# A change to a kernel

A Trainium2 kernel in raw Bass. Each change is traced through the code before it is run; then its result is given, and at the end why.

## The inputs

The reference program's inputs, by name, type and shape:

~~~text
x: float32 [16, 128, 512]
ctx_512: float32 [16, 128, 128]
L0_xattn_q_norm_w: float32 [512]
L0_xattn_k_norm_w: float32 [128]
L0_xattn_w_out: float32 [512, 512]
L0_ffn_w_up_q: int32 [2048, 512]
L0_ffn_w_up_scale: float32 [2048, 8]
L0_ffn_b_up: float32 [2048]
L0_ffn_w_up_lora_a: float32 [512, 16]
L0_ffn_w_up_lora_b: float32 [16, 2048]
L0_ffn_w_down_q: int32 [512, 2048]
L0_ffn_w_down_scale: float32 [512, 32]
L0_ffn_b_down: float32 [512]
L0_ffn_w_down_lora_a: float32 [2048, 16]
L0_ffn_w_down_lora_b: float32 [16, 512]
~~~

## The kernel

This version passes the check below. Parts that the changes do not touch are left out, as marked.

~~~python
from contextlib import ExitStack
import concourse.bass as bass
import numpy as np
from concourse import mybir
F32 = mybir.dt.float32
F32R = mybir.dt.float32r
F16 = mybir.dt.float16
I32 = mybir.dt.int32
ALU = mybir.AluOpType
ACT = mybir.ActivationFunctionType
AXX = mybir.AxisListType.X
P = 128
EPS = 1e-5
SCALE_STEPS = 17
XN_SCALE = 1024.0
W_TOP, A_TOP, X2_TOP = 2.0 ** 13, 2.0 ** 10, 2.0 ** 14
BIG = 1e30
BPB = 4
SLOTS = 32
BASE = (0, 5, 11, 17)
R_STATS, R_CENTRE, R_ROPE = 0, 1, 2
R_KTURN, R_QTURN = 2, 3
R_SCORES = (4, 5, 6, 7)
R_EXP = (5, 6, 7, 8)
R_PROBS = (6, 7, 8, 9)
# ... lines 26 to 32 stand in the diff
    CK = ctx.shape[2]
    HD, NG = 32, 4
    NN = C // HD // NG
    H = wuq.shape[0]
    R = wua.shape[1]
    KC, HC = C // P, H // P
    NBLK = B // BPB
    QB = 64
    SC = float(np.float32(1.0) / np.sqrt(np.float32(HD)))
    assert T == P and CK == P and NBLK == 4 and HC == 16 and KC == 4 and NN == 4
    with ExitStack() as es:
        def sb(name, shape, dt=F32):
            return es.enter_context(nc.sbuf_tensor(name, shape, dt))
        def sem(name):
            return es.enter_context(nc.semaphore(name))
        wu_hi, wu_lo = sb("wu_hi", [P, KC, H], F16), sb("wu_lo", [P, KC, H], F16)
        wd_hi, wd_lo = sb("wd_hi", [P, HC, C], F16), sb("wd_lo", [P, HC, C], F16)
        wo_hi, wo_lo = sb("wo_hi", [P, NN, C], F32R), sb("wo_lo", [P, NN, C], F32R)
# ... lines 51 to 58 left out
        wo_raw = low_area[:, 0:2048].rearrange("p (j c) -> p j c", c=C)
        a_nat = low_area[:, 3072:3072 + (KC + HC) * R]
        a_parts = (low_area[:, 3392:3392 + (KC + HC) * R * 3 // 2].bitcast(F16)
# ... lines 62 to 64 left out
        qw_bc, kw_bc = high_area[:, 2368:2368 + C], high_area[:, 2880:2880 + CK]
        relu = sb("relu", [P, 2, BPB * P])
        R3 = 3 * R
        b_up_in, b_dn_in = high_area[0:R3, 0:H], sb("b_dn_in", [R3, C])
        b_up3 = low_area[0:R3, 2048:3072].bitcast(F16)
        a_dn3 = relu[0:R3].rearrange("p a b -> p (a b)").bitcast(F16)
        a_up3, b_dn3 = sb("a_up3", [R3, C], F16), sb("b_dn3", [R3, C], F16)
# ... lines 72 to 75 left out
        cw, sw = sb("cw", [P, C]), sb("sw", [P, C])
        cwk, swk = sb("cwk", [P, CK]), sb("swk", [P, CK])
        tabs = sb("tabs", [P, 2 * P + 2 * HD])
        ident, mask = tabs[:, 0:P], tabs[:, P:2 * P]
        cos_s, sin_s = tabs[:, 2 * P:2 * P + HD], tabs[:, 2 * P + HD:]
# ... lines 81 to 90 left out
        b_nat = sb("b_nat", [HC, P])
# ... lines 92 to 102 left out
        s_up, s_dn = sb("s_up", [P, HC, C // QB]), sb("s_dn", [P, KC, H // QB])
        b_up = sb("b_up", [P, HC])
        tops, tops_all = sb("tops", [P, 8]), sb("tops_all", [P, 8])
        tmp = sb("tmp", [P, 16])
        kap = sb("kap", [P, 8])
        su, sd = sb("su", [P, 1]), sb("sd", [P, 1])
        def bank(name):
            return es.enter_context(nc.psum_tensor(name, [P, 512], F32))
        ff = [bank("ff0"), bank("ff1")]
        sbk = [bank("sb0"), bank("sb1")]
        tb = [bank("tb0"), bank("tb1")]
        pvb = bank("pvb")
        prb = bank("prb")
        norm_w_in = sem("norm_w_in")
        consts_in, scales_in, wout_in = sem("consts_in"), sem("scales_in"), sem("wout_in")
# ... lines 118 to 122 left out
        y_free = [sem(f"y_free{i}") for i in range(BPB)]
        tops_zero, tops_ready, tops_reduced = sem("tops_zero"), sem("tops_ready"), sem("tops_reduced")
        scale_steps, scales_ready = sem("scale_steps"), sem("scales_ready")
        tables_ready, pool_consts, diag_zero = sem("tables_ready"), sem("pool_consts"), sem("diag_zero")
        bias_scaled = sem("bias_scaled")
        a_high, a_low, b_high, b_low = sem("a_high"), sem("a_low"), sem("b_high"), sem("b_low")
        ident_cast, b_turned = sem("ident_cast"), sem("b_turned")
        a_turned, a_copied = sem("a_turned"), sem("a_copied")
        wo_ordered = sem("wo_ordered")
        wo_turned, wo_high, wo_low = sem("wo_turned"), sem("wo_high"), sem("wo_low")
# ... lines 133 to 152 left out
        wo_nat = y
        def after(eng, s, value):
            if not isinstance(value, int) or value > 0:
                eng.wait_ge(s, value)
        def halves(v, swap):
            v = v.rearrange("p (h s d) -> p h s d", s=2, d=HD // 2)
            return v[:, :, ::-1, :] if swap else v
        def scale_of(t):
            g, j = divmod(t, 4)
            v = s_up[:, t, :] if g < 4 else s_dn[:, j, 8 * (g - 4):8 * (g - 4) + 8]
            return v.unsqueeze(2).broadcast_to([P, 8, QB])
# ... lines 164 to 169 stand in the diff
        def _(sp):
            def load_batch(A, c):
                after(sp, x1_ready, 4 * A - 3 + c)
                sp.dma_start(xt[:, c, :], x[4 * A + c]).then_inc(x_in[c], 16)
                after(sp, heads_out, 4 * A - 3 + c)
                sp.dma_start(kvt[:, c, :], ctx[4 * A + c]).then_inc(kv_in[c], 16)
            def load_group(g):
                if g >= 4:
# ... lines 178 to 196 stand in the diff
            load_batch(0, 3)
            for g in range(4, 8):
                load_group(g)
            with sp.Fori(0, NBLK - 1) as i:
                for c in range(BPB):
                    load_batch(i + 1, c)
        @block.gpsimd
        def _(pool):
            pool.dma_start(b_up_flat, wub.rearrange("r (a c) -> (r a) c", a=P // R)).then_inc(b_flat_in, 16)
# ... lines 206 to 220 stand in the diff
                pool.wait_ge(wq_in[g % 4], 16 * (g // 4 + 1))
                pool.tensor_scalar(v, vi, -7.5, 1.0, ALU.add, ALU.mult).then_inc(deq_g1, 1)
                pool.wait_ge(deq_g1, t // 2 + 1)
# ... lines 224 to 230 stand in the diff
                    p = c % 2
                    if r in R_PROBS:
                        m = r - R_PROBS[0]
                        pool.wait_ge(inv_sums, 4 * (n - 1) + m + 1)
# ... lines 235 to 240 stand in the diff
                    p = c % 2
                    if r == R_STATS:
                        pool.wait_ge(kv_in[c], 16 * A + 16)
                        kv = kvt[:, c, :]
                        after(pool, k_turned, n - 1)
                        pool.tensor_tensor(k_cos[:], kv, cwk[:], ALU.mult).then_inc(k_parts, 1)
                        pool.tensor_tensor(halves(k_sin[:], False), halves(kv, True), halves(swk[:], False),
                                           ALU.mult).then_inc(k_parts, 1)
                        pool.wait_ge(k_parts, 2 * n)
                        pool.tensor_tensor(k_sum[:], k_cos[:], k_sin[:], ALU.add).then_inc(k_summed, 1)
                        pool.wait_ge(norm_args, 2 * n)
                        pool.tensor_tensor(inv[:, p, :], arg[:, p, :], minus_half[:], ALU.pow).then_inc(norms, 1)
                        pool.wait_ge(norms, n)
                        pool.wait_ge(k_summed, n)
                        pool.tensor_tensor(k[:], k_sum[:], inv[:, p, 1:2].broadcast_to([P, CK]), ALU.mult).then_inc(k_ready, 1)
                    if r == R_CENTRE:
                        pool.wait_ge(x_centred, n)
                        pool.tensor_tensor(t_cos[:], xc[:], cw[:], ALU.mult).then_inc(q_cos, 1)
                    if r == R_PROJ:
                        pool.wait_ge(arg2_ready, n)
                        pool.tensor_tensor(inv2[:, p:p + 1], arg2[:, p:p + 1], minus_half[:, 0:1],
                                           ALU.pow).then_inc(norm2, 1)
            def residual(F, c):
# ... lines 264 to 284 stand in the diff
        @block.scalar
        def _(act):
            act.dma_start(tabs[:], tabs_d).then_inc(consts_in, 16)
            act.dma_start(a_nat[:, 0:KC * R].rearrange("p (c r) -> p c r", r=R),
                          wua.rearrange("(c p) r -> p c r", p=P)).then_inc(scales_in, 16)
            act.dma_start(a_nat[:, KC * R:].rearrange("p (c r) -> p c r", r=R),
                          wda.rearrange("(c p) r -> p c r", p=P)).then_inc(scales_in, 16)
            act.dma_start(b_nat[:], bu.rearrange("(c p) -> c p", p=P)).then_inc(scales_in, 16)
            def order_wout():
                act.wait_ge(wout_in, 16)
                for j in range(KC):
                    act.activation(wo_nat[:, j, :].rearrange("p (n g d) -> p n g d", g=NG, d=HD),
                                   wo_raw[:, j, :].rearrange("p (g n d) -> p n g d", g=NG, d=HD),
# ... lines 298 to 313 stand in the diff
                    act.wait_ge(a_turned, i + 1)
                    act.activation(dst, ff[i % 2][0:R3, :].bitcast(F16)[:, 0:n], ACT.Copy).then_inc(a_copied, 1)
            def weights(s):
                act.wait_ge(w_turned, s + 1)
                dst = wu_hi[:, s % 4, 512 * (s // 4):512 * (s // 4) + 512] if s < 16 else wd_hi[:, s - 16, :]
                act.activation(dst, ff[s % 2][:], ACT.Copy).then_inc(w_high, 1)
            def attention(A, s):
                for c in range(BPB):
                    r = s - BASE[c]
                    n = 4 * A + c + 1
                    p = c % 2
                    if r == R_STATS:
                        act.wait_ge(kv_in[c], 16 * A + 16)
                        act.activation(sq_junk[:], kvt[:, c, :], ACT.Square, accum_out=ssq[:, p:p + 1]).then_inc(ctx_sq, 1)
                    if r == R_KTURN:
                        act.wait_ge(k_turned, n)
                        if isinstance(A, int) and c == 0:
                            act.wait_ge(diag_zero, 2)
                        for g in range(NG):
                            d = slice(HD * g, HD * g + HD)
                            last = act.activation(kD_hi[d, g, :], pvb[d, 0:P], ACT.Copy)
                        last.then_inc(k_high, 1)
                    if r == R_QTURN:
                        act.wait_ge(q_turned, n)
                        act.activation(qT_hi[:].rearrange("p n t -> p (n t)"), prb[:], ACT.Copy).then_inc(q_high, 1)
                    if r in R_PT:
                        m = r - R_PT[0]
                        act.wait_ge(probs_turned, 4 * (n - 1) + m + 1)
                        act.activation(prT[:, :, m, :], tb[m % 2][:].rearrange("p (g t) -> p g t", g=NG),
                                       ACT.Copy).then_inc(probsT, 1)
                    if r == R_PV:
                        act.wait_ge(heads_out, n)
                        act.activation(oT_hi[:].rearrange("p n t -> p (n t)"), pvb[:], ACT.Copy).then_inc(o_high, 1)
                    if s == TURN2[c]:
                        act.wait_ge(xn2_turned, n)
                        act.activation(xnT_hi[:, :, P * c:P * c + P], prb[:].rearrange("p (k t) -> p k t", k=KC),
                                       ACT.Copy, scale=XN_SCALE).then_inc(xn_high, 1)
                for c in range(BPB):
                    r = s - BASE[c]
                    n = 4 * A + c + 1
                    p = c % 2
                    if r in R_EXP:
                        m = r - R_EXP[0]
                        act.wait_ge(row_max, 4 * (n - 1) + m + 1)
                        for g in range(NG):
                            j = 4 * m + g
                            last = act.activation(pr[:, m, g, :], pr[:, m, g, :], ACT.Exp,
                                                  bias=nmax[:, p, j:j + 1], scale=-1.0,
                                                  accum_out=rsum[:, p, j:j + 1])
                        last.then_inc(exps, 1)
            def hidden(F, h):
# ... lines 365 to 367 left out
                act.activation(relu[:, h % 2, :], ff[h % 2][:], ACT.Relu, bias=b_up[:, h:h + 1],
                               scale=su[:]).then_inc(relu_done, 1)
                act.wait_ge(relu_done, 16 * F + h + 1)
                act.activation(x2_hi[:, h, :], relu[:, h % 2, :], ACT.Copy).then_inc(x2_high, 1)
            def store(F, t):
                act.wait_ge(down_read, 4 * F + 4 + t + 1)
                act.dma_start(out_v[4 * F + t], y[:, t, :]).then_inc(y_free[t], 16)
            def feed_forward(F, s):
                if 1 <= s <= 16:
                    hidden(F, s - 1)
                if s in (20, 24, 28):
                    store(F, (s - 20) // 4)
            for s in range(SLOTS + LAG + 1):
                if s > LAG:
                    weights(s - LAG - 1)
                if s < SLOTS:
                    attention(0, s)
# ... lines 385 to 397 stand in the diff
                    feed_forward(i, s)
                    attention(i + 1, s)
                store(i, 3)
            for s in range(SLOTS):
                feed_forward(NBLK - 1, s)
            store(NBLK - 1, 3)
            for t in range(BPB):
                act.wait_ge(y_free[t], 16 * NBLK + 16)
        @block.tensor
        def _(pe):
            def turn(dst, src, **kw):
                return pe.matmul(dst, src, ident[0:src.shape[0], 0:src.shape[0]], is_transpose=True, **kw)
            def wout_turn(m):
                if m == 0:
                    pe.wait_ge(consts_in, 16)
                    pe.wait_ge(wo_ordered, KC)
# ... lines 414 to 429 stand in the diff
                                            a_parts[:, b].rearrange("p k r -> p (k r)"), ident16[:])
                    last.then_inc(a_turned, 1)
            def weights(s):
                if s < 2:
                    pe.wait_ge(a_copied, 3)
                elif s < 30:
                    pe.wait_ge(w_low, s - 1)
# ... lines 437 to 452 stand in the diff
                for t in range(4):
                    last = turn(ff[s % 2][:, P * t:P * t + P], stage[:, g % 4, t, P * j:P * j + P],
                                start=False, stop=(t == 3), skip_group_check=True)
                last.then_inc(w_turned, 1)
            def attention(A, s):
                for c in range(BPB):
                    r = s - BASE[c]
                    n = 4 * A + c + 1
                    if r == R_KTURN:
                        pe.wait_ge(k_ready, n)
                        if isinstance(A, int) and c == 0:
                            pe.wait_ge(consts_in, 16)
                        after(pe, o_low, 4 * A + before(PV_AT, s))
                        turn(pvb[:, 0:P], k[:], start=True, stop=True).then_inc(k_turned, 1)
                    if r == R_QTURN:
                        pe.wait_ge(q_ready, n)
                        after(pe, x1_ready, 4 * A + before(PROJ_AT, s))
                        after(pe, xn_low, 4 * A + before(TURN2, s))
                        for m in range(NN):
                            last = turn(prb[:, P * m:P * m + P], q[:, P * m:P * m + P], start=True, stop=True)
                        last.then_inc(q_turned, 1)
                    if r in R_SCORES:
                        m = r - R_SCORES[0]
# ... lines 476 to 481 stand in the diff
                            last = pe.matmul(sbk[m % 2][:], a[:, m, :], b[:].rearrange("p g t -> p (g t)"),
                                             start=(i == 0), stop=(i == 2))
                        last.then_inc(scores, 1)
# ... lines 485 to 492 stand in the diff
                        last.then_inc(probs_turned, 1)
                    if r == R_PV:
                        pe.wait_ge(probsT, 4 * n)
                        after(pe, o_low, n - 1)
                        for g in range(NG):
                            d = slice(HD * g, HD * g + HD)
                            last = pe.matmul(pvb[d, :], kvt[:, c, d], prT[:, g].rearrange("p n t -> p (n t)"),
                                             start=True, stop=True)
                        last.then_inc(heads_out, 1)
                    if r == R_PROJ:
                        pe.wait_ge(o_low, n)
                        after(pe, x1_ready, n - 1)
                        after(pe, xn_low, 4 * A + before(TURN2, s))
                        if isinstance(A, int) and c == 0:
                            pe.wait_ge(wo_low, NN)
                        terms = ((oT_hi, wo_hi), (oT_lo, wo_hi), (oT_hi, wo_lo))
                        for i, (a, b) in enumerate(terms):
                            for m in range(NN):
                                last = pe.matmul(prb[:], a[:, m, :], b[:, m, :],
                                                 start=(i == 0 and m == 0), stop=(i == 2 and m == NN - 1))
                        last.then_inc(projected, 1)
                    if s == TURN2[c]:
# ... lines 515 to 517 left out
                        for m in range(KC):
                            last = turn(prb[:, P * m:P * m + P], xn2[:, c % 2, P * m:P * m + P], start=True, stop=True)
                        last.then_inc(xn2_turned, 1)
            def feed_forward(F, s):
                if s < HC:
# ... lines 523 to 529 left out
                    for m in range(KC):
                        for i, (a, b) in enumerate(terms):
                            last = pe.matmul(ff[s % 2][:], a[:, m, P * s:P * s + P], b[:, m, :],
                                             start=(m == 0 and i == 0), stop=(m == KC - 1 and i == 2))
                    last.then_inc(up_done, 1)
                else:
                    t, part = divmod(s - HC, 4)
# ... lines 537 to 542 left out
                    for h in range(4 * part, 4 * part + 4):
                        if t == 0:
                            pe.wait_ge(x2_low, 16 * F + h + 1)
                        for i, (a, b) in enumerate(terms):
                            last = pe.matmul(ff[t % 2][:], a[:, h, P * t:P * t + P], b[:, h, :],
                                             start=(h == 0 and i == 0), stop=(h == HC - 1 and i == 2))
                    if part == 3:
                        last.then_inc(down_done, 1)
# ... lines 551 to 562 stand in the diff
            pe.wait_ge(w_low, 28)
            pe.wait_ge(down_read, 4)
            with pe.Fori(0, NBLK - 1) as i:
                for s in range(SLOTS):
                    attention(i + 1, s)
                    feed_forward(i, s)
            for s in range(SLOTS):
                feed_forward(NBLK - 1, s)
# ... lines 571 to 580 stand in the diff
                dve.wait_ge(scales_in, 16 * 5)
                dve.wait_ge(b_flat_in, 16 * 2)
                for j, v in enumerate((s_up[:].rearrange("p a b -> p (a b)"), s_dn[:].rearrange("p a b -> p (a b)"),
                                       a_nat[:, 0:KC * R], a_nat[:, KC * R:], b_up_flat, b_dn_flat, b_nat[:])):
                    dve.tensor_reduce(tops[0:v.shape[0], j:j + 1], v, AXX, ALU.max,
                                      apply_absolute_value=True).then_inc(tops_ready, 1)
# ... lines 587 to 629 stand in the diff
                dve.wait_ge(wq_in[g % 4], 16 * (g // 4 + 1))
                dve.scalar_tensor_tensor(stage[:, g % 4, j, :].rearrange("p (b c) -> p b c", c=QB),
                                         stage_i[:, g % 4, j, :].rearrange("p (b c) -> p b c", c=QB), -7.5,
                                         scale_of(t), ALU.add, ALU.mult).then_inc(deq_v, 1)
            def weights(s):
                dve.wait_ge(w_high, s + 1)
                cols = slice(512 * (s // 4), 512 * (s // 4) + 512)
# ... lines 637 to 643 stand in the diff
                    p = c % 2
                    if r in R_PROBS:
# ... lines 646 to 651 stand in the diff
                    p = c % 2
                    if r == R_STATS:
                        dve.wait_ge(x_in[c], 16 * A + 16)
                        dve.bn_stats(stats[:, p, :], xt[:, c, :]).then_inc(x_stats, 1)
                    if r == R_CENTRE:
                        dve.wait_ge(norms, n)
                        after(dve, q_cos, n - 1)
                        dve.tensor_scalar(xc[:], xt[:, c, :], mv[:, p, 0:1], inv[:, p, 0:1],
                                          ALU.subtract, ALU.mult).then_inc(x_centred, 1)
                        dve.wait_ge(x_centred, n)
                        dve.tensor_tensor(halves(t_sin[:], False), halves(xc[:], True), halves(sw[:], False),
                                          ALU.mult).then_inc(q_sin, 1)
                    if r == R_ROPE:
                        dve.wait_ge(q_cos, n)
                        dve.wait_ge(q_sin, n)
                        after(dve, q_turned, n - 1)
                        dve.tensor_tensor(q[:].rearrange("p (n g d) -> p g n d", g=NG, d=HD),
# ... lines 669 to 674 stand in the diff
                        dve.scalar_tensor_tensor(pr[:, m], sbk[m % 2][:].rearrange("p (g t) -> p g t", g=NG), -SC,
                                                 mask.unsqueeze(1).broadcast_to([P, NG, P]),
                                                 ALU.mult, ALU.add).then_inc(masked, 1)
                        dve.wait_ge(masked, 4 * (n - 1) + m + 1)
                        dve.tensor_reduce(nmax[:, p, 4 * m:4 * m + 4], pr[:, m], AXX, ALU.min).then_inc(row_max, 1)
            def attention_late(A, s):
                for c in range(BPB):
                    r = s - BASE[c]
                    n = 4 * A + c + 1
                    p = c % 2
                    if r == R_STATS:
                        dve.wait_ge(ctx_sq, n)
                        dve.wait_ge(x_stats, n)
                        dve.tensor_scalar(arg[:, p, 1:2], ssq[:, p:p + 1], 1.0 / CK, EPS,
                                          ALU.mult, ALU.add).then_inc(norm_args, 1)
                        dve.bn_aggr(mv[:, p, :], stats[:, p, :]).then_inc(x_moments, 1)
                        dve.wait_ge(x_moments, n)
                        dve.tensor_scalar(arg[:, p, 0:1], mv[:, p, 1:2], 1.0 + EPS, EPS * EPS,
                                          ALU.mult, ALU.add).then_inc(norm_args, 1)
                    if r == R_KTURN:
# ... lines 695 to 697 left out
                        for g in range(NG):
                            d = slice(HD * g, HD * g + HD)
                            last = dve.tensor_tensor(kD_lo[d, g, :], pvb[d, 0:P], kD_hi[d, g, :].bitcast(F32),
# ... lines 701 to 712 left out
                    if r == R_PROJ:
# ... lines 714 to 722 left out
                        dve.tensor_scalar(arg2[:, p:p + 1], mv2[:, p, 1:2], EPS, None, ALU.add).then_inc(arg2_ready, 1)
                    if r == R_NORM2:
                        dve.wait_ge(norm2, n)
                        after(dve, xn2_turned, n - 2)
                        dve.tensor_scalar(xn2[:, p, :], x1[:, c, :], mv2[:, p, 0:1], inv2[:, p:p + 1],
                                          ALU.subtract, ALU.mult).then_inc(xn2_ready, 1)
                    if s == TURN2[c]:
                        dve.wait_ge(xn_high, n)
                        dve.scalar_tensor_tensor(xnT_lo[:, :, P * c:P * c + P], prb[:].rearrange("p (k t) -> p k t", k=KC),
                                                 XN_SCALE, xnT_hi[:, :, P * c:P * c + P],
                                                 ALU.mult, ALU.subtract).then_inc(xn_low, 1)
            def result(F, t):
                dve.wait_ge(down_done, 4 * F + t + 1)
                dve.wait_ge(y_base, 4 * F + t + 1)
                dve.scalar_tensor_tensor(y[:, t, :], ff[t % 2][:], sd[:], y[:, t, :],
                                         ALU.mult, ALU.add).then_inc(down_read, 1)
            def x2_lows(F, s):
                if 1 <= s <= 16:
# ... lines 741 to 767 stand in the diff
                result(i, 3)
            for s in range(SLOTS):
# ... lines 770 to 776 left out
def shape_tables(T=128, HD=32, theta=10000.0):
    f = np.float32
    inv_freq = f(1.0) / np.power(f(theta), np.arange(0, HD, 2, dtype=f) / f(HD)).astype(f)
# ... lines 780 to 799 left out
~~~

## The check

Each version is built for the chip and then run in the instruction-level simulator with its race detector on. The run must end, and the outputs must be finite and agree with the reference within bounds. A version can fail by a data race, a semaphore race, a deadlock, NaN or inf, wrong values, a read of memory that it has not written, or a refusal by the build. The simulator fills memory that was never written with NaN and refuses most reads of bytes that still belong to an earlier tile. The race detector takes semaphore waits and drains, with what follows from them, as order. Queue order serves between TensorE's matmuls and transposes, except in the row-tile case below; on another engine it does not order a compute instruction's write after an earlier compute instruction's read, whatever the distance. It also counts as data races, when nothing orders them, two engines on one PSUM bank and 32-partition quadrant, reads included; two matmuls from different row tiles of one tiling mode into one bank and quadrant; and two Pool instructions in which different Q7 cores both read or both write the same 16 partitions, the cores being counted from each operand's start partition. A wait on an engine's compute instruction covers its earlier compute instructions. Most reads of SBUF or PSUM bytes last written under another tensor's name are refused, padding included.

## Change 1, to the kernel above

~~~diff
--- before.py
+++ after.py
@@ -26,7 +26,9 @@
 R_PT = (7, 8, 9, 10)
 R_PV, R_PROJ, R_NORM2 = 11, 12, 13
 TURN2 = (16, 19, 25, 31)
-LAG = 6
+DEQ_LEAD = 5
+WOUT_AT = 3
+LAG = 3
 def build(nc, x, ctx, qw, kw, wo, wuq, wus, bu, wua, wub, wdq, wds, bd, wda, wdb,
           tabs_d, out):
     B, T, C = x.shape
@@ -164,6 +166,11 @@
         block = es.enter_context(nc.Block())
         def before(slots, s, itself=False):
             return sum(v < s or (itself and v == s) for v in slots)
+        b_pieces = ((b_up3[:, 0:512], b_up_in[:, 0:512], 4), (b_up3[:, 512:], b_up_in[:, 512:], 4),
+                    (b_dn3[:], b_dn_in[:], 5))
+        def tiles_to_dequantise(s):
+            t = s - LAG + DEQ_LEAD
+            return range(DEQ_LEAD - LAG + 2) if s == 1 else range(t, t + 1) if 1 < s and t < SLOTS else ()
         PV_AT = tuple(v + R_PV for v in BASE)
         PROJ_AT = tuple(v + R_PROJ for v in BASE)
         @block.sync
@@ -178,19 +185,19 @@
                     after(sp, w_turned, 4 * (g - 3))
                 src = wuq_v[g] if g < 4 else wdq_v[g - 4]
                 sp.dma_start(stage_i[:, g % 4], src).then_inc(wq_in[g % 4], 16)
+            sp.dma_start(s_up[:], wus.rearrange("(c p) b -> p c b", p=P)).then_inc(scales_in, 16)
+            sp.dma_start(s_dn[:], wds.rearrange("(c p) b -> p c b", p=P)).then_inc(scales_in, 16)
             load_batch(0, 0)
-            for src, dst in ((qw, qw_bc), (kw, kw_bc)):
+            for src, dst in ((kw, kw_bc), (qw, qw_bc)):
                 n = src.shape[0]
                 sp.dma_start(dst, src.rearrange("(a n) -> a n", a=1).broadcast_to([P, n])).then_inc(norm_w_in, 16)
-            sp.dma_start(s_up[:], wus.rearrange("(c p) b -> p c b", p=P)).then_inc(scales_in, 16)
-            sp.dma_start(s_dn[:], wds.rearrange("(c p) b -> p c b", p=P)).then_inc(scales_in, 16)
-            sp.dma_start(wo_raw, wo.rearrange("(j p) c -> p j c", p=P)).then_inc(wout_in, 16)
+            load_group(0)
             load_batch(0, 1)
-            load_group(0)
             for i in range(3):
                 sp.dma_start(b_up_in[R * i:R * i + R], wub).then_inc(b_in, 16)
                 sp.dma_start(b_dn_in[R * i:R * i + R], wdb).then_inc(b_in, 16)
             load_group(1)
+            sp.dma_start(wo_raw, wo.rearrange("(j p) c -> p j c", p=P)).then_inc(wout_in, 16)
             load_batch(0, 2)
             load_group(2)
             load_group(3)
@@ -206,15 +213,12 @@
             pool.dma_start(b_dn_flat, wdb.rearrange("r (a c) -> (r a) c", a=P // R)).then_inc(b_flat_in, 16)
             pool.dma_start(bd_bc[:], bd.rearrange("(a n) -> a n", a=1).broadcast_to([P, C])).then_inc(down_bias_in, 16)
             pool.memset(minus_half[:], -0.5).then_inc(pool_consts, 1)
-            pool.wait_ge(norm_w_in, 16 * 2)
-            pool.wait_ge(consts_in, 16)
-            for dst, w, tab, swap in ((cwk, kw_bc, cos_s, False), (swk, kw_bc, sin_s, True),
-                                      (cw, qw_bc, cos_s, False), (sw, qw_bc, sin_s, True)):
-                n = w.shape[1] // HD
-                pool.tensor_tensor(halves(dst[:], False), halves(w, swap),
-                                   tab.rearrange("p (s d) -> p s d", s=2).unsqueeze(1).broadcast_to([P, n, 2, HD // 2]),
-                                   ALU.mult).then_inc(tables_ready, 1)
-            pool.wait_ge(tables_ready, 4)
+            def rotary_tables(*tables):
+                for dst, w, tab, swap in tables:
+                    n = w.shape[1] // HD
+                    pool.tensor_tensor(halves(dst[:], False), halves(w, swap),
+                                       tab.rearrange("p (s d) -> p s d", s=2).unsqueeze(1).broadcast_to([P, n, 2, HD // 2]),
+                                       ALU.mult).then_inc(tables_ready, 1)
             def dequant(t):
                 g, j = divmod(t, 4)
                 v, vi = stage[:, g % 4, j, :], stage_i[:, g % 4, j, :]
@@ -224,7 +228,7 @@
                 pool.wait_ge(scales_ready, 2)
                 pool.tensor_tensor(v.rearrange("p (b c) -> p b c", c=QB), v.rearrange("p (b c) -> p b c", c=QB),
                                    scale_of(t), ALU.mult).then_inc(deq_g, 1)
-            def attention(A, s):
+            def probabilities(A, s):
                 for c in range(BPB):
                     r = s - BASE[c]
                     n = 4 * A + c + 1
@@ -235,6 +239,7 @@
                         pool.tensor_tensor(pr[:, m], pr[:, m],
                                            rinv[:, p, 4 * m:4 * m + 4].unsqueeze(2).broadcast_to([P, NG, P]),
                                            ALU.mult).then_inc(probs, 1)
+            def attention(A, s):
                 for c in range(BPB):
                     r = s - BASE[c]
                     n = 4 * A + c + 1
@@ -264,21 +269,29 @@
                 pool.wait_ge(x1_ready, 4 * F + c + 1)
                 pool.wait_ge(y_free[c], 16 * F + 16)
                 pool.tensor_tensor(y[:, c, :], x1[:, c, :], bd_bc[:], ALU.add).then_inc(y_base, 1)
+            pool.wait_ge(norm_w_in, 16 * 2)
+            pool.wait_ge(consts_in, 16)
+            rotary_tables((cwk, kw_bc, cos_s, False), (swk, kw_bc, sin_s, True))
+            pool.wait_ge(tables_ready, 2)
             attention(0, 0)
+            pool.wait_ge(tops_ready, 7)
+            pool.partition_all_reduce(tops_all[:], tops[:], P, bass.bass_isa.ReduceOp.max).then_inc(tops_reduced, 1)
+            rotary_tables((cw, qw_bc, cos_s, False), (sw, qw_bc, sin_s, True))
             for t in (kD_hi, kD_lo):
                 pool.memset(t[:].bitcast(F32), 0.0).then_inc(diag_zero, 1)
-            pool.wait_ge(tops_ready, 7)
-            pool.partition_all_reduce(tops_all[:], tops[:], P, bass.bass_isa.ReduceOp.max).then_inc(tops_reduced, 1)
+            pool.wait_ge(tables_ready, 4)
             for s in range(1, SLOTS + LAG):
+                probabilities(0, s)
+                for t in tiles_to_dequantise(s):
+                    if t % 2:
+                        dequant(t)
                 attention(0, s)
-                t = s - LAG + 4
-                if 0 <= t < SLOTS and t % 2:
-                    dequant(t)
             pool.wait_ge(down_bias_in, 16)
             with pool.Fori(0, NBLK - 1) as i:
                 for s in range(SLOTS):
                     if s < BPB:
                         residual(i, s)
+                    probabilities(i + 1, s)
                     attention(i + 1, s)
             for c in range(BPB):
                 residual(NBLK - 1, c)
@@ -298,16 +311,17 @@
                                    ACT.Copy).then_inc(wo_ordered, 1)
             def wout_high(m):
                 act.wait_ge(wo_turned, m + 1)
-                act.activation(wo_hi[:, m, :], ff[m % 2][:], ACT.Copy).then_inc(wo_high, 1)
+                act.activation(wo_hi[:, m, :], tb[m % 2][:], ACT.Copy).then_inc(wo_high, 1)
             def lora_high():
                 act.wait_ge(scale_steps, SCALE_STEPS)
-                for i in (0, 2):
-                    for cols, chunks, kx in ((slice(0, KC * R), slice(0, KC), 2), (slice(KC * R, None), slice(KC, None), 3)):
-                        act.activation(a_parts[:, chunks, i, :], a_nat[:, cols].rearrange("p (c r) -> p c r", r=R),
-                                       ACT.Identity, scale=kap[:, kx:kx + 1]).then_inc(a_high, 1)
+                for cols, chunks, kx in ((slice(0, KC * R), slice(0, KC), 2), (slice(KC * R, None), slice(KC, None), 3)):
+                    src = a_nat[:, cols].rearrange("p (c r) -> p c r", r=R)
+                    act.activation(a_parts[:, chunks, 0:3:2, :],
+                                   src.unsqueeze(2).broadcast_to([P, src.shape[1], 2, R]),
+                                   ACT.Identity, scale=kap[:, kx:kx + 1]).then_inc(a_high, 1)
                 act.wait_ge(b_in, 16 * 6)
-                act.activation(b_up3, b_up_in, ACT.Identity, scale=kap[0:R3, 4:5]).then_inc(b_high, 1)
-                act.activation(b_dn3[:], b_dn_in[:], ACT.Identity, scale=kap[0:R3, 5:6]).then_inc(b_high, 1)
+                for dst, src, kx in b_pieces:
+                    act.activation(dst, src, ACT.Identity, scale=kap[0:R3, kx:kx + 1]).then_inc(b_high, 1)
             def lora_copy():
                 for i, dst in enumerate((a_up3[:], a_dn3[:, 0:1024], a_dn3[:, 1024:2048])):
                     n = 1024 if i else 512
@@ -385,13 +399,13 @@
                 if s == 0:
                     act.wait_ge(consts_in, 16)
                     act.activation(ident16[:], ident, ACT.Copy).then_inc(ident_cast, 1)
+                if s == 1:
+                    lora_high()
+                if s == 2:
+                    lora_copy()
                     order_wout()
-                if 1 <= s <= NN:
-                    wout_high(s - 1)
-                if s == LAG - 3:
-                    lora_high()
-                if s == LAG - 1:
-                    lora_copy()
+                if WOUT_AT < s <= WOUT_AT + NN:
+                    wout_high(s - WOUT_AT - 1)
             act.wait_ge(bias_scaled, 1)
             with act.Fori(0, NBLK - 1) as i:
                 for s in range(SLOTS):
@@ -414,16 +428,14 @@
                 if m >= 2:
                     pe.wait_ge(wo_low, m - 1)
                 for j in range(KC):
-                    last = turn(ff[m % 2][:, P * j:P * j + P], wo_nat[:, j, P * m:P * m + P], start=True, stop=True)
+                    last = turn(tb[m % 2][:, P * j:P * j + P], wo_nat[:, j, P * m:P * m + P], start=True, stop=True)
                 last.then_inc(wo_turned, 1)
             def lora_turn():
                 pe.wait_ge(ident_cast, 1)
-                pe.wait_ge(a_high, 4)
+                pe.wait_ge(a_high, 2)
                 pe.wait_ge(a_low, 2)
                 for i, chunks in enumerate((range(0, 4), range(4, 12), range(12, 20))):
-                    if i < 2:
-                        pe.wait_ge(wo_low, i + 3)
-                    else:
+                    if i == 2:
                         pe.wait_ge(a_copied, 1)
                     for j, b in enumerate(chunks):
                         last = pe.transpose(ff[i % 2][0:R3, 64 * j:64 * j + 64].bitcast(F16),
@@ -437,16 +449,16 @@
                 else:
                     pe.wait_ge(down_read, s - 29)
                 g, j = divmod(s, 4)
-                if s == 0:
-                    pe.wait_ge(b_high, 2)
-                    pe.wait_ge(b_low, 2)
+                if s in (0, 4):
+                    pe.wait_ge(b_high, 1 if s == 0 else 3)
+                    pe.wait_ge(b_low, 1 if s == 0 else 3)
                 if s < 16:
                     a, b = a_up3[:, P * j:P * j + P], b_up3[:, 512 * g:512 * g + 512]
                 else:
                     a, b = a_dn3[:, P * (s - 16):P * (s - 16) + P], b_dn3[:]
                 lora = pe.matmul(ff[s % 2][:], a, b, start=True, stop=False, skip_group_check=True)
-                if s < BPB:
-                    lora.then_inc(y_free[s], 16)
+                if 8 <= s < 8 + BPB:
+                    lora.then_inc(y_free[s - 8], 16)
                 if j == 0:
                     pe.wait_ge(deq_v, 2 * g + 2)
                     pe.wait_ge(deq_g, 2 * g + 2)
@@ -476,6 +488,8 @@
                         if m == 0:
                             pe.wait_ge(q_low, n)
                             pe.wait_ge(k_low, n)
+                            if isinstance(A, int) and c == 0:
+                                pe.wait_ge(bias_scaled, 1)
                         after(pe, masked, 4 * (n - 1) + m - 1)
                         terms = ((qT_hi, kD_hi), (qT_lo, kD_hi), (qT_hi, kD_lo))
                         for i, (a, b) in enumerate(terms):
@@ -485,8 +499,8 @@
                     if r in R_PT:
                         m = r - R_PT[0]
                         pe.wait_ge(probs, 4 * (n - 1) + m + 1)
-                        if isinstance(A, int) and c == 0 and m == 0:
-                            pe.wait_ge(bias_scaled, 1)
+                        if isinstance(A, int) and c == 0 and m < 2:
+                            pe.wait_ge(wo_low, NN - 1 + m)
                         after(pe, probsT, 4 * (n - 1) + m - 1)
                         for g in range(NG):
                             last = turn(tb[m % 2][:, P * g:P * g + P], pr[:, m, g, :], start=True, stop=True)
@@ -551,12 +565,12 @@
             for s in range(SLOTS + LAG):
                 if s < SLOTS:
                     attention(0, s)
-                if s < NN:
-                    wout_turn(s)
-                if s == 2:
+                if WOUT_AT <= s < WOUT_AT + NN:
+                    wout_turn(s - WOUT_AT)
+                if s == 1:
                     pe.wait_ge(scales_in, 16 * 5)
-                    turn(tb[0][:, 0:HC], b_nat[:], start=True, stop=True).then_inc(b_turned, 1)
-                if s == LAG - 2:
+                    turn(sbk[0][:, 0:HC], b_nat[:], start=True, stop=True).then_inc(b_turned, 1)
+                if s == 1:
                     lora_turn()
                 if s >= LAG:
                     weights(s - LAG)
@@ -571,10 +585,11 @@
         @block.vector
         def _(dve):
             step = [0]
-            def link(ins):
+            def link(ins, wait=True):
                 step[0] += 1
                 ins.then_inc(scale_steps, 1)
-                dve.wait_ge(scale_steps, step[0])
+                if wait:
+                    dve.wait_ge(scale_steps, step[0])
             def find_tops():
                 dve.memset(tops[:], 0.0).then_inc(tops_zero, 1)
                 dve.wait_ge(tops_zero, 1)
@@ -587,43 +602,42 @@
             def find_scales():
                 dve.wait_ge(tops_reduced, 1)
                 lora, deq, wtop, wpow, ytop, atop, apow = (tmp[:, 2 * i:2 * i + 2] for i in range(7))
-                link(dve.tensor_tensor(lora, tops_all[:, 2:4], tops_all[:, 4:6], ALU.mult))
-                link(dve.tensor_scalar(deq, tops_all[:, 0:2], 7.5, 1e-30, ALU.mult, ALU.add))
+                link(dve.tensor_tensor(lora, tops_all[:, 2:4], tops_all[:, 4:6], ALU.mult), wait=False)
+                link(dve.tensor_scalar(deq, tops_all[:, 0:2], 7.5, 1e-30, ALU.mult, ALU.add), wait=False)
                 link(dve.tensor_scalar(atop, tops_all[:, 2:4], 1e-30, None, ALU.add))
                 link(dve.scalar_tensor_tensor(wtop, lora, float(R), deq, ALU.mult, ALU.add))
                 link(dve.scalar_tensor_tensor(ytop[:, 0:1], wtop[:, 0:1], float(C), tops_all[:, 6:7], ALU.mult, ALU.add))
-                for dst, src in ((wpow, wtop), (apow, atop), (ytop[:, 1:2], ytop[:, 0:1])):
-                    link(dve.tensor_scalar(dst.bitcast(I32), src.bitcast(I32), 0x7F800000, None, ALU.bitwise_and))
-                link(dve.reciprocal(kap[:, 0:2], wpow))
-                link(dve.reciprocal(kap[:, 2:4], apow))
+                for dst, src, wait in ((wpow, wtop, False), (apow, atop, False), (ytop[:, 1:2], ytop[:, 0:1], True)):
+                    link(dve.tensor_scalar(dst.bitcast(I32), src.bitcast(I32), 0x7F800000, None, ALU.bitwise_and), wait)
+                link(dve.reciprocal(kap[:, 0:2], wpow), wait=False)
+                link(dve.reciprocal(kap[:, 2:4], apow), wait=False)
                 link(dve.reciprocal(kap[:, 6:7], ytop[:, 1:2]))
-                link(dve.tensor_scalar(kap[:, 0:2], kap[:, 0:2], W_TOP, None, ALU.mult))
-                link(dve.tensor_scalar(kap[:, 2:4], kap[:, 2:4], A_TOP, None, ALU.mult))
+                link(dve.tensor_scalar(kap[:, 0:2], kap[:, 0:2], W_TOP, None, ALU.mult), wait=False)
+                link(dve.tensor_scalar(kap[:, 2:4], kap[:, 2:4], A_TOP, None, ALU.mult), wait=False)
                 link(dve.tensor_scalar(kap[:, 6:7], kap[:, 6:7], X2_TOP, None, ALU.mult))
-                link(dve.scalar_tensor_tensor(kap[:, 4:6], kap[:, 0:2], 1.0 / A_TOP, apow, ALU.mult, ALU.mult))
-                link(dve.tensor_scalar(su[:], wpow[:, 0:1], kap[:, 6:7], 1.0 / (W_TOP * XN_SCALE), ALU.mult, ALU.mult))
-                link(dve.tensor_scalar(sd[:], wpow[:, 1:2], ytop[:, 1:2], 1.0 / (W_TOP * X2_TOP), ALU.mult, ALU.mult))
+                link(dve.scalar_tensor_tensor(kap[:, 4:6], kap[:, 0:2], 1.0 / A_TOP, apow, ALU.mult, ALU.mult), wait=False)
+                link(dve.tensor_scalar(su[:], wpow[:, 0:1], kap[:, 6:7], 1.0 / (W_TOP * XN_SCALE), ALU.mult, ALU.mult), wait=False)
+                link(dve.tensor_scalar(sd[:], wpow[:, 1:2], ytop[:, 1:2], 1.0 / (W_TOP * X2_TOP), ALU.mult, ALU.mult), wait=False)
                 for v, kx in ((s_up[:], kap[:, 0:1]), (s_dn[:], kap[:, 1:2])):
                     dve.tensor_scalar(v, v, kx, None, ALU.mult).then_inc(scales_ready, 1)
                 assert step[0] == SCALE_STEPS
                 dve.wait_ge(b_turned, 1)
-                dve.tensor_scalar(b_up[:], tb[0][:, 0:HC], kap[:, 6:7], None, ALU.mult).then_inc(bias_scaled, 1)
+                dve.tensor_scalar(b_up[:], sbk[0][:, 0:HC], kap[:, 6:7], None, ALU.mult).then_inc(bias_scaled, 1)
                 dve.wait_ge(scales_ready, 2)
             def lora_low():
-                dve.wait_ge(a_high, 4)
+                dve.wait_ge(a_high, 2)
                 for cols, chunks, kx in ((slice(0, KC * R), slice(0, KC), 2), (slice(KC * R, None), slice(KC, None), 3)):
                     dve.scalar_tensor_tensor(a_parts[:, chunks, 1, :], a_nat[:, cols].rearrange("p (c r) -> p c r", r=R),
                                              kap[:, kx:kx + 1], a_parts[:, chunks, 0, :],
                                              ALU.mult, ALU.subtract).then_inc(a_low, 1)
-                dve.wait_ge(b_high, 2)
                 rows = slice(2 * R, R3)
-                dve.scalar_tensor_tensor(b_up3[rows], b_up_in[rows], kap[rows, 4:5], b_up3[rows],
-                                         ALU.mult, ALU.subtract).then_inc(b_low, 1)
-                dve.scalar_tensor_tensor(b_dn3[rows], b_dn_in[rows], kap[rows, 5:6], b_dn3[rows],
-                                         ALU.mult, ALU.subtract).then_inc(b_low, 1)
+                for i, (dst, src, kx) in enumerate(b_pieces):
+                    dve.wait_ge(b_high, i + 1)
+                    dve.scalar_tensor_tensor(dst[rows], src[rows], kap[rows, kx:kx + 1], dst[rows],
+                                             ALU.mult, ALU.subtract).then_inc(b_low, 1)
             def wout_low(m):
                 dve.wait_ge(wo_high, m + 1)
-                dve.tensor_tensor(wo_lo[:, m, :], ff[m % 2][:], wo_hi[:, m, :].bitcast(F32),
+                dve.tensor_tensor(wo_lo[:, m, :], tb[m % 2][:], wo_hi[:, m, :].bitcast(F32),
                                   ALU.subtract).then_inc(wo_low, 1)
             def dequant(t):
                 g, j = divmod(t, 4)
@@ -637,7 +651,7 @@
                 hi, lo = ((wu_hi[:, s % 4, cols], wu_lo[:, s % 4, cols]) if s < 16 else
                           (wd_hi[:, s - 16, :], wd_lo[:, s - 16, :]))
                 dve.tensor_tensor(lo, ff[s % 2][:], hi, ALU.subtract).then_inc(w_low if s < 28 else down_read, 1)
-            def attention_early(A, s):
+            def inverse_sums(A, s):
                 for c in range(BPB):
                     r = s - BASE[c]
                     n = 4 * A + c + 1
@@ -646,6 +660,7 @@
                         m = r - R_PROBS[0]
                         dve.wait_ge(exps, 4 * (n - 1) + m + 1)
                         dve.reciprocal(rinv[:, p, 4 * m:4 * m + 4], rsum[:, p, 4 * m:4 * m + 4]).then_inc(inv_sums, 1)
+            def attention_early(A, s):
                 for c in range(BPB):
                     r = s - BASE[c]
                     n = 4 * A + c + 1
@@ -669,6 +684,10 @@
                                           t_cos[:].rearrange("p (g n d) -> p g n d", g=NG, d=HD),
                                           t_sin[:].rearrange("p (g n d) -> p g n d", g=NG, d=HD),
                                           ALU.add).then_inc(q_ready, 1)
+                for c in range(BPB):
+                    r = s - BASE[c]
+                    n = 4 * A + c + 1
+                    p = c % 2
                     if r in R_SCORES:
                         m = r - R_SCORES[0]
                         dve.wait_ge(scores, 4 * (n - 1) + m + 1)
@@ -741,27 +760,30 @@
                     h = s - 1
                     dve.wait_ge(x2_high, 16 * F + h + 1)
                     dve.tensor_tensor(x2_lo[:, h, :], relu[:, h % 2, :], x2_hi[:, h, :], ALU.subtract).then_inc(x2_low, 1)
-            for s in range(SLOTS + LAG + 1):
+            for s in range(SLOTS + LAG + 2):
+                if s < SLOTS:
+                    inverse_sums(0, s)
+                if s == 1:
+                    find_scales()
+                if s > LAG + 1:
+                    weights(s - LAG - 2)
+                for t in tiles_to_dequantise(s):
+                    if t % 2 == 0:
+                        dequant(t)
                 if s < SLOTS:
                     attention_early(0, s)
                     attention_late(0, s)
                 if s == 0:
                     find_tops()
-                if 1 <= s <= NN:
-                    wout_low(s - 1)
-                if s == LAG - 4:
-                    find_scales()
-                if s == LAG - 3:
+                if s == 1:
                     lora_low()
-                t = s - LAG + 4
-                if 0 <= t < SLOTS and t % 2 == 0:
-                    dequant(t)
-                if s > LAG:
-                    weights(s - LAG - 1)
+                if WOUT_AT < s <= WOUT_AT + NN:
+                    wout_low(s - WOUT_AT - 1)
             with dve.Fori(0, NBLK - 1) as i:
                 for s in range(SLOTS):
                     if s in (20, 24, 28):
                         result(i, (s - 20) // 4)
+                    inverse_sums(i + 1, s)
                     attention_early(i + 1, s)
                     x2_lows(i, s)
                     attention_late(i + 1, s)
~~~

### Trace

**Step 1. The hunks in order.**
- Constants: `LAG` goes from 6 to 3; `DEQ_LEAD = 5` and `WOUT_AT = 3` are new.
- Helpers: `b_pieces` (three pieces over `b_up3`, `b_dn3`) and `tiles_to_dequantise(s)`.
- SP: load order changes for `s_up`, `s_dn`, the norm weights, group 0 and `wo_raw`.
- Pool: the four rotary tables become `rotary_tables`. `cwk`/`swk` are built before `attention(0, 0)`; `cw`/`sw` after it and after `partition_all_reduce`. `probabilities` is split off and the dequant is moved.
- ACT: `wout_high` reads `tb`; `a_high` now counts 2, `b_high` 3; the setup slots move.
- PE: `wout_turn` writes `tb`; the bias turn writes `sbk[0]`; `lora_turn` runs at s=1; the `y_free` increments move to tiles 8..11; `bias_scaled` and `wo_low` waits move.
- DVE: `link(wait=False)`, bias read from `sbk[0]`, three `b_low` pieces, `inverse_sums` split, loop body reordered.

**Step 2. Tile coverage.** For s=1, `range(5 - 3 + 2)` gives 0..3. For s=2, t=4; for s=29, t=31; for s=30, t=32 yields nothing. All 32 tiles occur once, even ones on DVE, odd ones on Pool. PE `weights(s)` runs at slot s+3. At g=4 it needs `deq_v` 10, reached with tile 18 at DVE slot 16, while PE is at slot 19. Groups 4 and up wait for `w_turned` 4, which PE reaches in slot 6, ahead of slot 14. The loop ends are 35 for PE, 36 for ACT and 37 for DVE, so tile 31 is reached on each (31+3, 31+4, 31+5).

**Step 3. Does `link(wait=False)` leave a stale read?** Steps 1 and 2 are covered by the wait for 3, then 4 and 5 wait singly. Steps 6 and 7 are covered by the wait for 8, the reciprocals 9 and 10 by 11, the multiplies 12 and 13 by 14. Steps 15, 16 and 17 write `kap[:, 4:6]`, `su` and `sd`. The next reader on ACT waits `scale_steps` 17; DVE's own later readers follow `dve.wait_ge(scales_ready, 2)`, which is raised by later DVE instructions. The Trainium skill's VectorE page says that the DRAIN does not make a same-engine read-after-write safe, so these waits are required; each dependent read has one. The total is 3+1+1+3+3+3+3 = 17.

**Step 4. Banks.** `wout_turn(m)` uses tb0, tb1, tb0, tb1 in slots 3..6. For m=2 it waits `wo_low` 1 and for m=3 `wo_low` 2, each set by the previous reader of that bank, itself after `wo_high`. `R_PT` of c=0 starts at s=7 on tb0 with `wo_low` 3 (m=0..2 read) and at s=8 on tb1 with `wo_low` 4. The bias turn in `sbk[0]` is read by the `b_up` instruction, and the first score at s=4 waits `bias_scaled` 1. `lora_turn` writes fresh ff0 and ff1, then ff0 again after `a_copied` 1; `weights(0)` waits `a_copied` 3. No bank is shared unordered.

**Step 5. `y` under `wo_nat`.** `residual(0, c)` waits `y_free[c]` 16, now raised by LoRA matmuls 8..11 at PE slots 11..14, later than `wout_turn(3)` at slot 6. That closes this reuse.

**Step 6. Can slot 1 lock up?** DVE `find_scales` waits `tops_reduced`, from Pool after `attention(0, 0)`, which needs `norm_args` 2 (DVE slot 0), and `tops_ready` 7 (DVE slot 0). It then waits `b_turned`: PE issues that in slot 1 before `lora_turn`. ACT `lora_high` waits 17 steps and six `b_in` loads. PE waits `a_high` 2 and `a_low` 2; DVE gives the latter at the end of slot 1. ACT reaches `lora_copy` in slot 2. There is no cycle. The matching increments are 2 for `a_high` and 3 for `b_high`.

**Step 7. New operands.** The A activation writes `[P, n, 2, R]`, parts 0 and 2, from a broadcast source of the same shape; it stays within one partition row. In each group of b pieces, DVE waits `b_high` i+1 before its low part. PE needs 1 for the first piece (tiles 0..3) and 3 from tile 4. Tiles 4..7 read columns 512..1023 of the fp16 view; piece 2 covers `512:`. These close.

**Step 8. Who orders the moved rotary tables for their readers?** `cwk` and `swk` are read on Pool after `tables_ready` 2. `cw` is read on Pool in `R_CENTRE`, after `pool.wait_ge(tables_ready, 4)`. `sw` has its reader on another engine:

`dve.tensor_tensor(halves(t_sin[:], False), halves(xc[:], True), halves(sw[:], False), ALU.mult)`

The waits ahead of it are `dve.wait_ge(norms, n)`, `after(dve, q_cos, n - 1)` and `dve.wait_ge(x_centred, n)`. For c=0, A=0, s=1, n=1: `norms` 1, no `q_cos` wait, and DVE's own `x_centred` 1. Before the change, Pool waited for all four tables before any `norms` increment, so `norms` 1 covered `sw`. Now the order on Pool is: tables `cwk`/`swk`, wait 2, `attention(0, 0)` with the `norms` increment, `tops_reduced`, then `rotary_tables((cw, ...), (sw, ...))`. `norms` 1 precedes the write of `sw`.

**Step 9. Does some other wait cover it?** The DVE program up to this read is fully printed. Slot 0 waits `x_in`, `ctx_sq`, `x_stats`, `x_moments`, `tops_zero`, `scales_in` and `b_flat_in`. Slot 1 waits `tops_reduced` (raised by the Pool instruction just ahead of the tables), `scale_steps`, `b_turned`, `scales_ready`, and `wq_in[0]` for tiles 0 and 2. `b_turned` comes from PE, which until then has waited only for `scales_in`. `wq_in[0]` comes from an SP DMA issued without any Pool wait. None of these follows the `sw` write. No DVE line waits on `tables_ready`. `q_cos` 1, which would imply the tables, is waited only at `R_ROPE` in slot 2, after the read.

So Pool writes `sw` and DVE reads it with nothing between them. In time, `find_scales` and two tile dequantisations probably let Pool finish first, so values may well be right, but the detector takes only waits and drains, with what follows from them, as order. If Pool were late, the read would meet memory that was never written.

**Step 10. Remaining places.** `kD_hi`/`kD_lo` memsets still precede `diag_zero` 2, which ACT waits for at slot 2. Pool `probabilities` before `attention` keeps its `inv_sums` waits, and DVE `inverse_sums` now runs before `attention_early` in each slot, needing only `exps` from ACT's same slot, whose `row_max` is one slot older.

**Step 11. Weighing.** The unordered `sw` access is present on every schedule and arises in slot 1, ahead of the wout and weight work. Banks, counts and deadlock checks closed. The forecast is a data race in SBUF on `sw`, Pool write against DVE read.

Verdict before the run: it fails with a data race (chance of passing: 4 in 100).

### Result

The version read memory that it had not written, or went out of bounds.

~~~text
RuntimeError: Attempt to read data for sbuf tensor sw (id: 24) accessed memory that's uninitialized
~~~

## Trying a fix

Steps 8 and 9 found this: `sw` in the message is read on DVE behind `norms` 1, before `tables_ready` 4. The same slip exposes `ident` to the bias turn without `consts_in`. Separately, `lora_turn` needs `a_copied` 1, which ACT reaches only after waiting for `k_turned` 1.

~~~diff
--- before.py
+++ after.py
@@ -402,6 +402,6 @@
                 if s == 1:
                     lora_high()
+                    lora_copy()
                 if s == 2:
-                    lora_copy()
                     order_wout()
                 if WOUT_AT < s <= WOUT_AT + NN:
@@ -569,4 +569,5 @@
                     wout_turn(s - WOUT_AT)
                 if s == 1:
+                    pe.wait_ge(consts_in, 16)
                     pe.wait_ge(scales_in, 16 * 5)
                     turn(sbk[0][:, 0:HC], b_nat[:], start=True, stop=True).then_inc(b_turned, 1)
@@ -671,4 +672,6 @@
                     if r == R_CENTRE:
                         dve.wait_ge(norms, n)
+                        if isinstance(A, int) and c == 0:
+                            dve.wait_ge(tables_ready, 4)
                         after(dve, q_cos, n - 1)
                         dve.tensor_scalar(xc[:], xt[:, c, :], mv[:, p, 0:1], inv[:, p, 0:1],
~~~

`tables_ready` 4 orders all of `sw` before DVE, and Pool reaches it without needing DVE slot 1. `consts_in` covers `ident`. With `lora_copy` in ACT slot 1, PE leaves `lora_turn` and can issue the key turn; `a_turned` needs `a_low` 2, which DVE gives before any slot 2 wait. No count changes. The main risk is an alias in left-out lines or another order fault that the early stop hid. Chance of passing: 82 in 100.

The patched version passed the check.

The pass confirms that the three hunks together suffice; the patched version was not run on a chip. "The same slip exposes `ident`" is false: ACT issues `tabs` before both `a_nat` loads. All three move 128 partitions over the same 16 DMA engines, and each engine's increment of `scales_in` lands after that engine's earlier writes, so `scales_in` 80 covers `tabs` and the `consts_in` wait is spare. The `tables_ready` wait stands ahead of the line that writes `xc`, which reads no table; ahead of the `t_sin` line it would have ordered `sw` as well. No run tested the `lora_copy` hunk alone.

## Why change 1 failed

The rule is that, in the check, most reads may not come before the first write of their bytes. Before the change, `pool.wait_ge(tables_ready, 4)` stood ahead of every `norms` increment and protected the DVE line.

A chip could be harmed too: the Trainium skill's architecture overview says that engines run in parallel and synchronize only through semaphores, so stale bytes could enter `t_sin` (not run).

The trace in hindsight. Step 9 went wrong in guessing that Pool "probably" finishes first. Nothing printed supported that, and an unordered first read can meet unwritten bytes, so an uninitialized read deserved weight beside the data race.

Step 6 is false: "ACT reaches `lora_copy` in slot 2. There is no cycle." In slot 1 PE sits in `lora_turn` at `pe.wait_ge(a_copied, 1)`, while ACT's `attention(0, 2)` precedes `lora_copy` and waits for a key turn that PE issues in its slot 2. That is a deadlock behind the reported fault, by the printed code (not run alone). The patched version lacks it, since `lora_copy` now runs in ACT slot 1. Following PE's slot 1 against ACT's order inside slot 2 would have shown it. Step 11's claim that the deadlock checks closed falls with it.

Step 10 also errs: `R_EXP` starts at 5 and `R_PROBS` at 6, so `inverse_sums` needs the previous slot's `exps`, not the same slot's. Step 2 is inexact as well: group 4 waits for `w_turned` 4, while groups 5, 6 and 7 wait for 8, 12 and 16.

To carry over. When a table's construction moves behind an increment that readers on other engines wait on, find for each reader a wait that still implies the write, and treat a missing one on a first write as a possible uninitialized read as well as a race. When setup calls move between slots, follow each engine's order inside the slot, including the attention waits ahead of the moved call.
